# A change to a kernel

A Trainium2 kernel in raw Bass. Each change is traced through the code before it is run; then its result is given, and at the end why.

## The inputs

From the reference program:

~~~python
kernel_name = 'mk_decoder_preln_d4_seqx_r4_610c40'
~~~

The reference program's inputs, by name, type and shape:

~~~text
x: float32 [8, 256, 256]
ctx_1024: float32 [8, 256, 256]
mask_Bx1xSxS2_ik0: int32 [8, 1, 256, 256]
mask_Bx1xS2_ik0: int32 [8, 1, 256]
mask_BxS2_bk1: bool [8, 256]
L0_attn_in_proj_w: float32 [4864, 256]
L0_attn_in_proj_b: float32 [4864]
L0_attn_conv_w: float32 [2304, 4]
L0_attn_dt_bias: float32 [32]
L0_attn_A_log: float32 [32]
L0_attn_L: float32 [32, 15]
L0_attn_D: float32 [32]
L0_attn_norm_w: float32 [2048]
L0_attn_out_proj_w: float32 [256, 2048]
L0_attn_out_proj_b: float32 [256]
L0_xattn_Wq: float32 [256, 256]
L0_xattn_bq: float32 [256]
L0_xattn_Wk: float32 [256, 256]
L0_xattn_bk: float32 [256]
L0_xattn_Wv: float32 [256, 256]
L0_xattn_bv: float32 [256]
L0_xattn_Wo: float32 [256, 256]
L0_xattn_bo: float32 [256]
L0_ffn_gate_w: float32 [8, 256]
L0_ffn_gate_b: float32 [8]
L0_ffn_w1: float32 [8, 256, 256]
L0_ffn_b1: float32 [8, 256]
L0_ffn_w3: float32 [8, 256, 256]
L0_ffn_b3: float32 [8, 256]
L0_ffn_w2: float32 [8, 256, 256]
L0_ffn_b2: float32 [8, 256]
L0_ffn_ws1: float32 [512, 256]
L0_ffn_bs1: float32 [512]
L0_ffn_ws3: float32 [512, 256]
L0_ffn_bs3: float32 [512]
L0_ffn_ws2: float32 [256, 512]
L0_ffn_bs2: float32 [256]
L1_attn_Wq: float32 [256, 256]
L1_attn_Wk: float32 [256, 256]
L1_attn_Wv: float32 [256, 256]
L1_attn_Wo: float32 [256, 256]
L1_attn_bo: float32 [256]
L1_attn_w: float32 [16]
L1_attn_v: float32 [16]
L1_xattn_Wv: float32 [256, 256]
L1_xattn_Wk: float32 [256, 256]
L1_xattn_Wq: float32 [256, 256]
L1_xattn_Wo: float32 [256, 256]
L1_xattn_bo: float32 [256]
L1_ffn_w_gate: float32 [768, 256]
L1_ffn_w_up: float32 [768, 256]
L1_ffn_w_down: float32 [256, 768]
L2_attn_A: float32 [64]
L2_attn_B: float32 [64, 256]
L2_attn_C: float32 [256, 64]
L2_attn_D: float32 [256]
L2_attn_log_dt: float32 [256]
L2_ffn_switch_w: float32 [256, 8]
L2_ffn_switch_b: float32 [8]
L2_ffn_w1: float32 [8, 256, 1024]
L2_ffn_b1: float32 [8, 1024]
L2_ffn_w2: float32 [8, 1024, 256]
L2_ffn_b2: float32 [8, 256]
L3_attn_Wq: float32 [256, 256]
L3_attn_bq: float32 [256]
L3_attn_Wk: float32 [256, 256]
L3_attn_bk: float32 [256]
L3_attn_Wv: float32 [256, 256]
L3_attn_bv: float32 [256]
L3_attn_gamma: float32 [256]
L3_attn_beta: float32 [256]
L3_xattn_Wq: float32 [256, 512]
L3_xattn_Wkv: float32 [256, 1024]
L3_xattn_Wo: float32 [512, 256]
L3_xattn_ln_x_g: float32 [256]
L3_xattn_ln_x_b: float32 [256]
L3_xattn_ln_l_g: float32 [256]
L3_xattn_ln_l_b: float32 [256]
L3_xattn_ln_o_g: float32 [256]
L3_xattn_ln_o_b: float32 [256]
L3_ffn_gate_w: float32 [8, 256]
L3_ffn_we_gate: float32 [8, 256, 256]
L3_ffn_we_up: float32 [8, 256, 256]
L3_ffn_we_down: float32 [8, 256, 256]
L3_ffn_ws_gate: float32 [512, 256]
L3_ffn_ws_up: float32 [512, 256]
L3_ffn_ws_down: float32 [256, 512]
~~~

## The kernel

This version passes the check below. Parts that the changes do not touch are left out, as marked.

~~~python
from contextlib import ExitStack
import math
import numpy as np
import concourse.bass as bass
from concourse import mybir
P = 128
B, T, D = 8, 256, 256
N = B * T
NT = N // P
KD = D // P
TB = T // P
BLK = 512
# ... lines 13 to 81 left out
        nc, sig = self.nc, Signals(self.nc, tag)
# ... lines 83 to 98 left out
    sig = Signals(nc, tag)
# ... lines 100 to 119 left out
    sig = Signals(nc, tag)
# ... lines 121 to 194 left out
def routed(c, tag, top, F, gated, biases, renorm=False, capacity=None, shared=0, context=None):
    nc, w = c.nc, c.dram
    R, M, KINDS, SM = 8, F // P, 1 + gated, shared // P
    S = top * NT + R - 1
# ... lines 199 to 202 left out
    with ExitStack() as stack:
# ... lines 204 to 215 left out
        n_tiles, upto, before = sb("n_tiles", [P, R]), sb("upto", [P, R]), sb("before", [P, R])
# ... lines 217 to 248 left out
        sig = Signals(nc, tag)
# ... lines 250 to 262 left out
        with nc.Block() as block:
# ... lines 264 to 586 left out
            def _(dve):
# ... lines 588 to 632 left out
                ch.link(v.tensor_reduce(best[:, 0, :], prob[:], AX.X, ALU.max))
                v.tensor_tensor(prob[:], prob[:], bc(best[:, 0, :]), ALU.subtract).then_inc(sig("centred"), 1)
                dve.wait_ge(sig("exp"), 1)
                ch.link(v.tensor_reduce(wsum[:], prob[:], AX.X, ALU.add))
                ch.link(v.reciprocal(wsum[:], wsum[:]))
                ch.link(v.tensor_tensor(prob[:], prob[:], bc(wsum[:]), ALU.mult))
                for k in range(top):
                    ch.link(v.tensor_reduce(best[:, k, :], prob[:], AX.X, ALU.max))
                    ch.link(v.tensor_tensor(tmp[:], prob[:], bc(best[:, k, :]), ALU.is_equal))
                    ch.link(v.scalar_tensor_tensor(out=tmp[:], in0=tmp[:], scalar=-64.0, in1=each(iota[:, 0:R]), op0=ALU.mult, op1=ALU.add))
                    ch.link(v.tensor_reduce(wsum[:], tmp[:], AX.X, ALU.min))
# ... lines 644 to 662 left out
                for k in range(top):
                    ch.link(v.tensor_tensor(tmp[:], onehot[k][:], spot[:], ALU.mult))
                    ch.link(v.tensor_reduce(place[:, k, :], tmp[:], AX.X, ALU.add))
                v.tensor_copy(place_i[:], place[:]).then_inc(sig("place"), 1)
                ch.link(v.tensor_tensor(over[:], upto[:].unsqueeze(1).to_broadcast([P, S, R]), iota[:].unsqueeze(2).to_broadcast([P, S, R]), ALU.is_le))
                ch.link(v.tensor_reduce(owner[:], over[:], AX.X, ALU.add))
                ch.link(v.tensor_scalar(owner[:], owner[:], float(R - 1), None, ALU.min))
                v.tensor_copy(owner_i[:], owner[:]).then_inc(sig("owner"), 1)
                if capacity:
                    ch.link(v.tensor_scalar(spot[:], counted[:, 0:NT, :], float(capacity), None, ALU.is_lt))
                    for k in range(top):
                        ch.link(v.tensor_tensor(tmp[:], onehot[k][:], spot[:], ALU.mult))
                        ch.link(v.tensor_reduce(wsum[:], tmp[:], AX.X, ALU.add))
# ... lines 676 to 765 left out
def softmax_attention(c, tag, H, rows, MQ, KT, DV, kind, scale, norm=None):
# ... lines 767 to 779 left out
    n, S = len(items), len(items[0][1])
# ... lines 781 to 798 left out
    with ExitStack() as stack:
# ... lines 800 to 895 left out
        sig = Signals(nc, tag)
        with nc.Fori(0, B // ROWS) as turn:
            with nc.Block() as block:
# ... lines 899 to 1132 left out
                def _(dve):
# ... lines 1134 to 1181 left out
                    def maximum(g):
# ... lines 1183 to 1185 left out
                        if causal:
                            for e, (t, at, nk) in enumerate(items[i][1]):
                                last = vec.tensor_reduce(nm[:, i, e:e + 1], s[:, at:at + nk], AX.X, ALU.max, negate=True)
                        else:
                            last = vec.tensor_reduce(nm[:, i, :], s[:].rearrange("p (e s) -> p e s", e=S), AX.X, ALU.max, negate=True)
# ... lines 1191 to 1274 left out
def layer2_xattn(c):
    nc, w = c.nc, c.dram
    normalise(c, "n2x", c.x, dstT=c.xT)
    with ExitStack() as stack:
# ... lines 1279 to 1285 left out
        sig = Signals(nc, "L2x")
        with nc.Fori(0, B // ROWS) as turn:
            with nc.Block() as block:
# ... lines 1289 to 1350 left out
                def _(dve):
# ... lines 1352 to 1361 left out
                    for i, (r, t) in enumerate(items):
# ... lines 1363 to 1375 left out
                        vec.tensor_reduce(nmax[:, i:i + 1], scores[i % 3][:], AX.X, ALU.max, negate=True).then_inc(sig("max"), 1)
# ... lines 1377 to 1392 left out
def layer1_ffn(c):
    nc, w = c.nc, c.dram
    I = 768
# ... lines 1396 to 1401 left out
    with ExitStack() as stack:
# ... lines 1403 to 1432 left out
        sig = Signals(nc, "L1f")
        with nc.Block() as block:
# ... lines 1435 to 1531 left out
            def _(dve):
                ch = Chain(dve, sig("dve_chain"))
                vec = nc.vector
                absmax = lambda o, a: vec.tensor_reduce(o, a, AX.X, ALU.max, apply_absolute_value=True)
                def dequantise(n):
                    a = nat[n].rearrange("p a b -> p (a b)").rearrange("p (g i) -> p g i", i=32)
                    wide = lambda t: t[:].unsqueeze(2).to_broadcast([P, 48, 32])
                    ch.link(vec.tensor_reduce(bs[:], a, AX.X, ALU.max, apply_absolute_value=True))
# ... lines 1540 to 1551 left out
                def of_units(which, n):
                    dve.wait_ge(sig("seen"), (which + 1) * UNITS)
                    ch.link(vec.tensor_reduce(s[n][:, 0:1], unit_max[:, which, :], AX.X, ALU.max))
# ... lines 1555 to 1592 left out
                vec.tensor_reduce(s["mix"][:, 0:1], mx[:, 0, :], AX.X, ALU.max).then_inc(sig("maxima"), 1)
# ... lines 1594 to 1611 left out
                vec.tensor_reduce(s["out"][:, 0:1], mx[:, 1, :], AX.X, ALU.max).then_inc(sig("maxima"), 1)
# ... lines 1613 to 1630 left out
def layer2_attn(c):
    nc, w = c.nc, c.dram
    L, S = 64, 64
# ... lines 1634 to 1637 left out
    with ExitStack() as stack:
# ... lines 1639 to 1642 left out
        with ExitStack() as inner:
# ... lines 1644 to 1652 left out
            with nc.Block() as block:
# ... lines 1654 to 1664 left out
                def _(dve):
# ... lines 1666 to 1673 left out
                    for k in range(KD):
                        dve.wait_ge(sig("powers"), k + 1)
                        ch.link(vec.tensor_tensor(ex[k][:], ex[k][:], cm[:, k, :].unsqueeze(1).to_broadcast([P, L, S]), ALU.mult))
                        ch.link(vec.tensor_reduce(taps[:, k, :], ex[k][:], AX.X, ALU.add))
# ... lines 1678 to 1699 left out
        sig = Signals(nc, "L2a")
# ... lines 1701 to 1769 left out
def layer3_attn(c):
    nc, w = c.nc, c.dram
    H, DH = 16, 16
    SHIFT = 0.21
    with ExitStack() as stack:
# ... lines 1775 to 1790 left out
        sig = Signals(nc, "L3a")
        with nc.Block() as block:
# ... lines 1793 to 1877 left out
            def _(dve):
# ... lines 1879 to 1892 left out
                def normaliser(r):
# ... lines 1894 to 1900 left out
                    ch.link(vec.tensor_reduce(z[:], tmp[:, :, 0, :].rearrange("p t (h d) -> p t h d", h=H), AX.X, ALU.add))
# ... lines 1902 to 1946 left out
def layer0_xattn(c):
    nc, w = c.nc, c.dram
    H, DH, G = 16, 16, 4
# ... lines 1950 to 1971 left out
        sig = Signals(nc, "L0x_z")
# ... lines 1973 to 1983 left out
        sig = Signals(nc, "L0x")
# ... lines 1985 to 2110 left out
                        pool.wait_ge(sig("k"), r + 1)
                        for e in range(2):
                            own = lambda a: a.rearrange("p t (u e d) -> p t u e d", e=2, d=DH)[:, :, :, e, :]
                            last = nc.gpsimd.tensor_copy(own(k2[r % 2][:, :, e, :]), own(k[r % 2][:]))
                        last.then_inc(sig("k2"), 1)
                    for r in range(ROWS):
                        keys(r)
                @block.vector
                def _(dve):
                    vec = nc.vector
                    wide = lambda a: a[:].unsqueeze(1).to_broadcast([P, TB, D])
                    by_token = lambda bank: bank[:].rearrange("p (t d) -> p t d", t=TB)
                    flat = lambda a: a[:].rearrange("p t d -> p (t d)")
                    def raw_keys(r):
                        bank = d_ring.take(dve)
                        d_ring.empty(vec.tensor_tensor(rk[:], by_token(bank), wide(bk), ALU.add))
                        dve.wait_ge(d_ring.emptied, d_ring.n_out)
                        vec.tensor_scalar(ek[:], rk[:], 0.0, None, ALU.min).then_inc(sig("k_min"), 1)
                    def keys(r):
                        dve.wait_ge(sig("exp_k"), r + 1)
                        vec.scalar_tensor_tensor(out=flat(k[r % 2]), in0=flat(rk), scalar=0.0, in1=flat(ek),
                                                 op0=ALU.max, op1=ALU.add).then_inc(sig("k"), 1)
                    def divide(r):
                        dve.wait_ge(sig("inverse"), KD * (r + 1))
                        dve.wait_ge(sig("weighted"), STEPS * (r + 1))
                        for t in range(TB):
                            ts = slice(t * P, (t + 1) * P)
                            vec.tensor_tensor(cT[:, :, ts], acc[t][:, 0:D].rearrange("p (m t) -> p m t", m=KD), den[r % 2][:, :, ts],
                                              ALU.mult).then_inc(sig("cT"), 1)
                    def denominators(r):
                        bank, d = d_ring.take(dve), den[r % 2]
                        d_ring.empty(vec.tensor_tensor(d[:], q[r % 2][:], bank[:].rearrange("p (m t) -> p m t", m=KD), ALU.mult))
                        dve.wait_ge(d_ring.emptied, d_ring.n_out)
                        vec.tensor_scalar(d[:], d[:], 1e-6, None, ALU.add).then_inc(sig("den"), 1)
                    def invert(r, m):
                        dve.wait_ge(sig("den"), r + 1)
                        d = den[r % 2][:, m, :]
                        vec.reciprocal(d, d).then_inc(sig("inverse"), 1)
                    def add(r):
                        bank = d_ring.take(dve)
                        if r:
                            dve.wait_ge(sig("added"), r)
                        d_ring.empty(vec.tensor_tensor(y[:], by_token(bank), wide(bo), ALU.add))
                        dve.wait_ge(d_ring.emptied, d_ring.n_out)
                        xr = c.x[:, bass.ts(row_of(r), TB), :]
                        vec.tensor_tensor(xr, xr, y[:], ALU.add).then_inc(sig("added"), 1)
                    def masks(u):
                        if u >= 2:
                            dve.wait_ge(sig("weighted"), u - 1)
                        for d in range(G):
                            bank = s_ring.take(dve)
                            s_ring.empty(vec.tensor_tensor(att[(u % 2) * G + d][:], bank[:, 0:3 * P], causal[:], ALU.mult))
                    raw_keys(0)
                    keys(0)
                    for u in range(total):
                        r, gi = divmod(u, STEPS)
                        if gi == 3 and r + 1 < ROWS:
                            raw_keys(r + 1)
                        masks(u)
                        if gi == 0:
                            if r:
                                divide(r - 1)
                            denominators(r)
                        if gi in (1, 2):
                            invert(r, gi - 1)
                        if gi == 2 and r:
                            add(r - 1)
                        if gi == 3 and r + 1 < ROWS:
                            keys(r + 1)
                    divide(ROWS - 1)
                    add(ROWS - 1)
            sig.clear()
        sig.close()
def layer0_attn(c):
    nc, w = c.nc, c.dram
    H, HD, DI, KC = 32, 64, 2048, 4
    MH = H * 16 // P
    MX = 18
    NPX, NPH = MX // 2, H // 2
    PAIRS = B * NPH
# ... lines 2191 to 2198 stand in the diff
    FIRST, LAST = -NPH, PAIRS + 6
    def items_at(s):
        rho, a = s // NPH + 1, s % NPH
        keys = [("F", s - 1, 0)] if s % 2 == 1 and 0 <= s - 1 < PAIRS else []
        if rho < B:
            keys += [("N", 0, 0), ("N", 0, 1)] if s == FIRST else []
            keys += [(what, rho, n) for what, n in A_AT.get(a, [])]
            keys += [("N", n, k) for n in BLOCK_AT.get(a, []) for k in range(KD)] if rho == 0 else []
        if a == 1 and 1 <= rho <= B:
            keys += [("XT", rho - 1, p) for p in (6, 7, 8)]
        if a == 3 and rho >= 2:
            keys.append(("SS", rho - 2, 0))
        if a % GRP == 2 and 0 <= s - 6 and s - 6 < PAIRS:
            keys.append(("O", (s - 6) // GRP, 0))
        if a % GRP == 3 and 0 <= s + 1 < PAIRS:
            keys.append(("E", s + 1, 0))
            keys += [("Z", s + 1, 0), ("Z", s + 3, 0)]
        return keys
    steps = range(FIRST, LAST)
    order = [key for s in steps for key in items_at(s)]
    index = {key: i for i, key in enumerate(order)}
    by_act = lambda key: key[0] in ("N", "D", "X", "XT", "Z", "E")
    n_emptied = {key: sum(by_act(other) == by_act(key) for other in order[:i + 1]) for i, key in enumerate(order)}
    xt = [a[:].rearrange("p a b -> p (a b)").rearrange("p (t e) -> p t e", t=TB) for a in (c.ctx, c.ctxT)]
    with ExitStack() as stack:
        sb = c.tiles(stack, "L0a")
        wd = sb("wd", [P, 2, KD, MH * P])
        wout = sb("wout", [P, DI // P, D])
        norm = sb("norm", [P, DI // P])
        bz, bx, bd = sb("bz", [P, DI // P]), sb("bx", [P, MX]), sb("bd", [P, 2, MH])
        conv = sb("conv", [P, MX, KC])
        lcol, nega, dtb = sb("lcol", [P, MH]), sb("nega", [P, MH]), sb("dtb", [P, MH])
        dh, bo = sb("dh", [P, H]), sb("bo", [P, D])
        pick, pick8 = sb("pick", [P, 2, P]), sb("pick8", [P, GRP, P])
        um, vm, near = sb("um", [P, T]), sb("vm", [P, P]), sb("near", [P, 3, P])
        ones, tiny = near[:, 1, :], sb("tiny", [P, 1])
        row = lambda n: w[n].rearrange("(a n) -> a n", a=1)
        first_consts = [(bx[:], w["L0a_bx"]), (conv[:], w["L0a_conv"]), (bd[:], w["L0a_bd"]), (lcol[:], w["L0a_l"]), (dtb[:], w["L0a_dtb"]),
                        (nega[:], w["L0a_alog"])]
        late_consts = [(norm[:], w["L0a_norm"]), (bz[:], w["L0a_bz"]), (dh[:], row("L0a_d").to_broadcast([P, H])),
                       (bo[:], row("L0a_bo").to_broadcast([P, D])), (pick[:], w["L0a_pick"]), (pick8[:], w["L0a_pick8"]), (um[:], w["L0a_u"]),
                       (vm[:], w["L0a_v"]), (near[:, 0:2, :], w["tri_strict_ones"][:, 0:2, :]), (near[:, 2, :], w["tri_strict_ones"][:, 0, :])]
        wx = [sb(f"wx{i}", [P, KD, 2 * P]) for i in range(3)]
        wz = [sb(f"wz{i}", [P, KD, GRP * P]) for i in range(2)]
        zT, yzT = sb("zT", [P, NZ, T]), sb("yzT", [P, NY, T])
        xc = [sb(f"xc{i}", [P, 2, KC - 1 + T]) for i in range(3)]
        xf = [sb(f"xf{i}", [P, 2, T]) for i in range(4)]
        bc = sb("bc", [P, 2, T])
        pre, sp = sb("pre", [P, 2, MH, T]), sb("sp", [P, 2, MH, T])
        gcT = sb("gcT", [P, MH, T])
        R, R8 = ([sb(f"{n}{i}", [P, MH, k]) for i in range(2)] for n, k in (("R", T), ("R8", P)))
        nb, coef = ([sb(f"{n}{i}", [P, TB, H]) for i in range(2)] for n in ("nb", "coef"))
        qk = [sb(f"qk{i}", [P, 3 * P]) for i in range(2)]
        gend = sb("gend", [P, MH])
        rise = [sb(f"rise{i}", [P, GRP, P]) for i in range(2)]
        qdiag, dtmp = sb("qdiag", [P, TB]), sb("dtmp", [P, TB, P])
        ru = [sb(f"ru{i}", [P, 2, T]) for i in range(2)]
        ex = [sb(f"ex{i}", [P, 2, T]) for i in range(3)]
        xs = [sb(f"xs{i}", [P, TB, T]) for i in range(2)]
        source_w, xw = [sb(f"source_w{i}", [P, H]) for i in range(2)], [sb(f"xw{i}", [P, T]) for i in range(2)]
        far = [sb(f"far{i}", [P, 2, P]) for i in range(2)]
        sum_sq, sq = sb("sum_sq", [P, 2 * T]), [sb(f"sq{i}", [P, 2 * T]) for i in range(2)]
        yacc = sb("yacc", [P, TB, D])
        ss = sb("ss", [P, TB, 4])
        stats, mv, rstd = sb("stats", [P, NT, 6]), sb("mv", [P, NT, 2]), sb("rstd", [P, NT, 3])
        normed = lambda n, j: xs[j // 2][:, j % 2, :] if n == 3 else (yzT if n == 1 else zT)[:, j, :]
        sig = Signals(nc, "L0a")
        with nc.Block() as block:
            rv = Ring(sig, "rv", c.banks[0:2])
            rs = Ring(sig, "rs", c.banks[2:4])
            y_bank = c.banks[4]
            emptied_by = lambda key: sig("misc_emptied_act" if by_act(key) else "misc_emptied_dve")
            bank_of = lambda key: c.banks[5 + index[key] % 3]
            chunk = lambda rho, p: NPX * rho + p
            def taken(eng, key):
                eng.wait_ge(emptied_by(key), n_emptied[key])
            def turned_out(eng, key):
                eng.wait_ge(sig("misc"), index[key] + 1)
                return bank_of(key)
            @block.sync
            def _(sync):
                sync.dma_start(c.x[:, 0:4, :], c.dram["x"][:, 0:4, :]).then_inc(sig("x_first"), 16)
                for s in steps:
                    for what, rho, n in items_at(s):
                        if what == "X":
                            q = chunk(rho, n)
                            if q >= 3:
                                sync.wait_ge(sig("misc"), index[("X", *divmod(q - 3, NPX))] + 1)
# ... lines 2287 to 2290 left out
                    if s == FIRST + 5:
                        for n in range(1, NBLK):
                            sync.dma_start(c.x[:, 4 * n:4 * n + 4, :], c.dram["x"][:, 4 * n:4 * n + 4, :]).then_inc(sig("x_others"), 16)
                        for to, come_from in late_consts:
                            sync.dma_start(to, come_from).then_inc(sig("late_consts"), 16)
# ... lines 2296 to 2307 left out
            def _(pe):
# ... lines 2309 to 2324 left out
                def project(rho, p):
                    bank, x, q = claim(("X", rho, p)), rows_of(rho), chunk(rho, p)
# ... lines 2327 to 2342 left out
                def turn(rho, p):
                    bank = claim(("XT", rho, p))
# ... lines 2345 to 2349 left out
                def inner(rho, _):
                    bank = claim(("QK", rho, 0))
# ... lines 2352 to 2354 left out
                def turn_rows(what, rho, t):
                    bank = claim((what, rho, t))
                    pe.wait_ge(sig("direct" if what == "TU" else "offset"), rho + 1)
                    for m in range(MH):
                        last = tp(bank[:, m * P:(m + 1) * P], (pre if what == "TU" else sp)[:, 1, m, t * P:(t + 1) * P], c.ident[:])
# ... lines 2360 to 2417 left out
                def values(g):
# ... lines 2419 to 2422 left out
                    if i % 2 == 0:
                        taken(pe, ("XT", r, i // 2 + 1))
# ... lines 2425 to 2436 left out
                for s in steps:
# ... lines 2438 to 2441 left out
                    if s == -2:
                        pe.wait_ge(sig("late_consts"), 16 * len(late_consts))
                    if s % 2 == 0 and 0 <= s + 2 < PAIRS:
                        picks(s + 2)
                    for what, rho, n in items_at(s):
                        if what in ("TU", "TN"):
                            turn_rows(what, rho, n)
                        else:
                            {"N": turn_x, "X": project, "D": decays, "XT": turn, "QK": inner, "Z": gate, "O": output, "SS": squares, "F": across, "E": rises}[what](rho, n)
            @block.scalar
            def _(act):
# ... lines 2453 to 2477 left out
                def decays(rho, n):
# ... lines 2479 to 2484 left out
                    if n == 2 and rho:
                        taken(act, ("TU", rho - 1, 1))
# ... lines 2487 to 2500 left out
                def biased(rho, p):
                    key, q = ("X", rho, p), chunk(rho, p)
# ... lines 2503 to 2508 left out
                def first_tap(rho, p):
                    q = chunk(rho, p)
                    taken(act, ("X", rho, p))
                    if q >= 4:
                        rho_, p_ = divmod(q - 4, NPX)
                        if p_:
                            turned_out(act, ("XT", rho_, p_))
# ... lines 2516 to 2519 left out
                def silu(rho, p):
                    q = chunk(rho, p)
                    act.wait_ge(sig("conv"), 2 * (q + 1))
                    if p == 0 and rho:
                        turned_out(act, ("QK", rho - 1, 0))
                    a((bc if p == 0 else xf[q % 4])[:], xf[q % 4][:], ACT.Silu).then_inc(sig("silu"), 1)
                def take_x(rho, p):
                    key = ("XT", rho, p)
# ... lines 2528 to 2557 left out
                for s in steps:
# ... lines 2559 to 2564 left out
                    if s == -1:
                        act.wait_ge(sig("late_consts"), 16 * len(late_consts))
# ... lines 2567 to 2573 left out
                    if rho < B:
                        for what, n in A_AT.get(at, []):
                            if what == "D":
                                decays(rho, n)
                            if what == "X":
                                biased(rho, n)
                                first_tap(rho, n)
                            if what == "XT":
# ... lines 2582 to 2619 left out
            def _(pool):
# ... lines 2621 to 2634 left out
                for s in steps:
                    if s % NPH == 3 and s // NPH + 1 < B:
                        scale_steps(s // NPH + 1)
                    if s == FIRST + 10:
                        pool.wait_ge(sig("late_consts"), 16 * len(late_consts))
# ... lines 2640 to 2646 left out
            def _(dve):
# ... lines 2648 to 2667 left out
                def values(n):
# ... lines 2669 to 2671 left out
                    taken(dve, ("XT", r, p))
# ... lines 2673 to 2730 left out
                def scan(rho):
                    g = R[rho % 2]
                    dve.wait_ge(sig("steps"), rho + 1)
                    for m in range(MH):
                        for t in range(TB):
                            first, end = t * P, (t + 1) * P - 1
                            back = lambda a: a[:, m, first:end][:, ::-1]
                            after = lambda a: a[:, m, first + 1:end + 1][:, ::-1]
                            last = vec.tensor_tensor_scan(back(gcT), ones[:, 0:P - 1], after(g), 0.0, ALU.mult, ALU.subtract)
                    ch.link(last)
                    ch.link(vec.tensor_tensor(gend[:], g[:, :, P], gcT[:, :, P], ALU.subtract))
                heads = lambda bank: bank[:].rearrange("p (h j) -> p h j", j=16)[:, :, 0]
                def products(rho):
                    key = ("QK", rho, 0)
                    bank = turned_out(dve, key)
                    blocks = bank[:, 0:3 * P].rearrange("p (k t) -> p k t", k=3)
                    ch.link(vec.tensor_tensor(dtmp[:], blocks[:, 0:3:2, :], c.ident[:].unsqueeze(1).to_broadcast([P, TB, P]), ALU.mult))
                    empty(vec.tensor_tensor(qk[rho % 2][:].rearrange("p (k t) -> p k t", k=3), blocks, near[:], ALU.mult), key)
                    taken(dve, key)
                    ch.link(vec.tensor_reduce(qdiag[:], dtmp[:], AX.X, ALU.add))
                def direct(rho):
                    for t in range(TB):
                        key = ("TU", rho, t)
                        bank = turned_out(dve, key)
                        empty(vec.tensor_scalar(coef[rho % 2][:, t, :], heads(bank), qdiag[:, t:t + 1], None, ALU.mult), key)
                    taken(dve, ("TU", rho, TB - 1))
                    vec.tensor_tensor(coef[rho % 2][:], coef[rho % 2][:], dh[:].unsqueeze(1).to_broadcast([P, TB, H]), ALU.add).then_inc(sig("coef"), 1)
                def levels(rho):
                    dve.wait_ge(sig("logs"), 2 * rho + 1)
                    ch.link(vec.scalar_tensor_tensor(out=f(sp[:, 0]), in0=f(sp[:, 0]), scalar=math.log(1e-9), in1=f(pre[:, 0]), op0=ALU.max, op1=ALU.min))
                    ch.link(vec.tensor_tensor(f(R[rho % 2][:]), f(sp[:, 0]), f(gcT[:]), ALU.add))
                    vec.tensor_tensor(R8[rho % 2][:], R[rho % 2][:, :, P:T], gend[:].unsqueeze(2).to_broadcast([P, MH, P]), ALU.add).then_inc(sig("R"), 1)
                def offset(rho):
                    dve.wait_ge(sig("logs"), 2 * rho + 2)
                    vec.tensor_tensor(f(sp[:, 1]), f(sp[:, 1]), f(gcT[:]), ALU.subtract).then_inc(sig("offset"), 1)
                def biases(rho):
                    for t in range(TB):
                        key = ("TN", rho, t)
                        bank = turned_out(dve, key)
                        empty(vec.tensor_copy(nb[rho % 2][:, t, :], heads(bank)), key)
                    taken(dve, ("TN", rho, TB - 1))
                    vec.sem_inc(sig("nb"), 1)
                def output(q):
                    key = ("O", q, 0)
                    bank = turned_out(dve, key)[:].rearrange("p (t d) -> p t d", t=TB)
                    empty(vec.tensor_copy(yacc[:], bank) if q % 4 == 0 else vec.tensor_tensor(yacc[:], yacc[:], bank, ALU.add), key)
                    taken(dve, key)
                def mean_square(r):
                    key = ("SS", r, 0)
                    bank = turned_out(dve, key)
                    empty(vec.tensor_scalar(ss[:, :, 1], bank[:, 0:TB], 1.0 / DI, 1e-5, ALU.mult, ALU.add), key)
                    taken(dve, key)
                    vec.sem_inc(sig("mean_sq"), 1)
                def finish(r):
                    dve.wait_ge(sig("rms"), r + 1)
                    for t in range(TB):
                        last = vec.scalar_tensor_tensor(out=yacc[:, t, :], in0=yacc[:, t, :], scalar=ss[:, t, 3:4], in1=bo[:], op0=ALU.mult, op1=ALU.add)
                    ch.link(last)
                    xr = c.x[:, r * TB:(r + 1) * TB, :]
                    vec.tensor_tensor(xr, xr, yacc[:], ALU.add)
                for i in range(3):
                    vec.memset(xc[i][:, :, 0:KC - 1], 0.0).then_inc(sig("pads"), 1)
                vec.memset(gcT[:].rearrange("p m (b t) -> p m b t", b=TB)[:, :, :, P - 1], 0.0)
                vec.memset(tiny[:], 1e-37).then_inc(sig("tiny"), 1)
                dve.wait_ge(sig("pads"), 3)
                dve.wait_ge(sig("x_first"), 16)
                variance(range(4))
                dve.wait_ge(sig("rstd"), 1)
                normalised(0)
                dve.wait_ge(sig("first_consts"), 16 * len(first_consts))
                vec.tensor_tensor(bd[:, 0, :], bd[:, 0, :], lcol[:], ALU.mult).then_inc(sig("bd"), 1)
                vec.tensor_tensor(bd[:, 1, :], bd[:, 1, :], dtb[:], ALU.add).then_inc(sig("bd"), 1)
                for s in steps:
                    rho, at = s // NPH + 1, s % NPH
                    if 0 <= s + 2 < PAIRS:
                        masked_rows(s + 2)
                    if 2 <= s <= PAIRS + 1:
                        gated(s - 2)
                    if 0 <= s < PAIRS:
                        attend(s)
                    if s % 2 == 0 and 0 <= s < PAIRS:
                        values(s // 2)
                    if s % 2 == 1 and 0 <= s - 1 < PAIRS:
                        across(s - 1)
                    if at == 3 and rho >= 2:
                        mean_square(rho - 2)
                    if rho < B:
                        if at == 1:
                            magnitude(rho, 0)
                            magnitude(rho, 1)
                        if at == 3 and rho == 0:
                            dve.wait_ge(sig("a"), 1)
# ... lines 2823 to 2834 stand in the diff
                            direct(rho)
                        if at == 11:
                            offset(rho)
                            levels(rho)
                        if at == 12:
                            biases(rho)
                        if at in CONV_AT:
                            convolve(rho, CONV_AT[at])
                        if at == 11 and rho == 0:
                            dve.wait_ge(sig("rstd"), 2)
                            for n in range(1, NBLK):
                                if n == 2:
                                    turned_out(dve, ("N", 0, KD - 1))
                                normalised(n)
                    if at % GRP == 2 and 0 <= s - 6 < PAIRS:
                        output((s - 6) // GRP)
                    if at == 4 and rho >= 2:
                        finish(rho - 2)
        sig.clear()
        sig.close()
def pack(inputs):
    i = {k: np.asarray(v) for k, v in inputs.items()}
    a = {}
    def rows(w):
        s = w.shape
        return np.ascontiguousarray(np.moveaxis(w.reshape(*s[:-2], s[-2] // P, P, s[-1]), -3, -2))
    def cols(v):
        return np.ascontiguousarray(np.swapaxes(v.reshape(*v.shape[:-1], v.shape[-1] // P, P), -1, -2))
    tok = lambda v: np.ascontiguousarray(v.reshape(NT, P, D).transpose(1, 0, 2))
    tr = lambda v: np.swapaxes(v, -1, -2)
    a["x"], a["ctx"] = tok(i["x"]), tok(i["ctx_1024"])
    a["ident"] = np.eye(P, dtype=np.float32)
    a["spare_ids"] = (np.arange(P)[:, None] + P * np.arange(SPARE // P)[None, :]).astype(np.float32)
    a["row_ids"] = (SPARE + np.arange(P)[:, None, None] + N * np.arange(2)[None, :, None] + P * np.arange(NT)[None, None, :]).astype(np.float32)
    earlier = (np.arange(P)[:, None] < np.arange(P)[None, :]).astype(np.float32)
    a["tri_strict_ones"] = np.stack([earlier, np.ones((P, P), np.float32)], 1)
    spread = lambda v: np.broadcast_to(v[:, None, :], (v.shape[0], P, v.shape[1]))
    def experts(tag, gate, ups, down, biases=None, down_b=None):
        parts = [rows(u).reshape(8, P, -1) for u in ups] + [rows(down).reshape(8, P, -1)]
        if biases:
            parts += [cols(b) for b in biases] + [spread(down_b)]
        a[f"{tag}_gate"], a[f"{tag}_w"] = rows(gate), np.concatenate(parts, 2)
    def shared(tag, ups, down):
        a[f"{tag}_s_up"], a[f"{tag}_s_down"] = np.stack([rows(u) for u in ups], 1), rows(down)
    experts("L0f", i["L0_ffn_gate_w"].T, [tr(i["L0_ffn_w1"]), tr(i["L0_ffn_w3"])], tr(i["L0_ffn_w2"]),
            [i["L0_ffn_b1"], i["L0_ffn_b3"]], i["L0_ffn_b2"])
    shared("L0f", [i["L0_ffn_ws1"].T, i["L0_ffn_ws3"].T], i["L0_ffn_ws2"].T)
    a["L0f_gate_b"] = i["L0_ffn_gate_b"]
    a["L0f_s_b"] = np.stack([cols(i["L0_ffn_bs1"]), cols(i["L0_ffn_bs3"])], 1)
    a["L0f_s_down_b"] = i["L0_ffn_bs2"]
    experts("L2f", i["L2_ffn_switch_w"], [i["L2_ffn_w1"]], i["L2_ffn_w2"], [i["L2_ffn_b1"]], i["L2_ffn_b2"])
    a["L2f_gate_b"] = i["L2_ffn_switch_b"]
    experts("L3f", i["L3_ffn_gate_w"].T, [tr(i["L3_ffn_we_gate"]), tr(i["L3_ffn_we_up"])], tr(i["L3_ffn_we_down"]))
    shared("L3f", [i["L3_ffn_ws_gate"].T, i["L3_ffn_ws_up"].T], i["L3_ffn_ws_down"].T)
    pack_attention(i, a, rows, cols, tr)
    return {k: np.ascontiguousarray(v) for k, v in a.items()}
def pack_attention(i, a, rows, cols, tr):
    t = np.arange(P)
    dist = np.abs(t[:, None] - t[None, :])
    dist1 = np.abs(P + t[:, None] - np.arange(T)[None, :])
    a["twin"] = (t[:, None] // 16 % 2 == np.arange(2)).astype(np.float32)
    a["distance"] = np.concatenate([dist, dist1], 1).astype(np.float32)
    a["future_neg"] = np.where(t[None, :] > t[:, None], -1e36, 0.0).astype(np.float32)
    a["L1a_wq"], a["L1a_wk"] = rows(i["L1_attn_Wq"]), rows(i["L1_attn_Wk"])
    a["L1a_wv"], a["L1a_wo"] = rows(i["L1_attn_Wv"]), rows(i["L1_attn_Wo"])
    a["L1a_bo"], a["L1a_w"], a["L1a_v"] = i["L1_attn_bo"], i["L1_attn_w"], i["L1_attn_v"]
    a["L1x_wq"], a["L1x_wk"] = rows(i["L1_xattn_Wq"].T), rows(i["L1_xattn_Wk"].T)
    a["L1x_wv"], a["L1x_wo"] = rows(i["L1_xattn_Wv"].T), rows(i["L1_xattn_Wo"].T)
    a["L1x_bo"] = i["L1_xattn_bo"]
    a["mask_pairs"] = i["mask_Bx1xSxS2_ik0"].reshape(B, TB, P, T).transpose(0, 2, 1, 3)
    a["mask_keys"] = i["mask_Bx1xS2_ik0"]
    a["mask_bool"] = i["mask_BxS2_bk1"].reshape(B, 1, T)
    a["L3x_wq"], a["L3x_wo"] = rows(i["L3_xattn_Wq"]), rows(i["L3_xattn_Wo"])
    a["L3x_wk"], a["L3x_wv"] = rows(i["L3_xattn_Wkv"][:, :512]), rows(i["L3_xattn_Wkv"][:, 512:])
    a["L3x_ln"] = np.stack([cols(i[f"L3_xattn_ln_{n}"]) for n in ("l_g", "l_b", "x_g", "x_b")], 1)
    a["L3x_og"], a["L3x_ob"] = i["L3_xattn_ln_o_g"], i["L3_xattn_ln_o_b"]
    for n in ("up", "gate", "down"):
        o, k = i[f"L1_ffn_w_{n}"].shape
        a[f"L1f_{n}"] = i[f"L1_ffn_w_{n}"].reshape(o // P, P, k).transpose(1, 0, 2)
    a["L2a_c"] = i["L2_attn_C"].reshape(KD, P, 64).transpose(1, 0, 2)
# ... lines 2915 to 2973 left out
        sig = Signals(nc, "last")
# ... lines 2975 to 2992 left out
~~~

## The check

Each version is built for the chip and then run in the instruction-level simulator with its race detector on. The run must end, and the outputs must be finite and agree with the reference within bounds. A version can fail by a data race, a semaphore race, a deadlock, NaN or inf, wrong values, a read of memory that it has not written, or a refusal by the build. The simulator fills memory that was never written with NaN and refuses most reads of bytes that still belong to an earlier tile.

## Change 1, to the kernel above

~~~diff
--- before.py
+++ after.py
@@ -2191,8 +2191,8 @@
     GRP = 4
     NZ, NY = 7, 6
     A_AT = {0: [("D", 0), ("D", 1)], 1: [("D", 2), ("D", 3)], 4: [("X", 0), ("X", 1)], 5: [("X", 2)], 8: [("X", 3), ("X", 4)],
-            9: [("X", 5), ("QK", 0), ("XT", 1), ("XT", 2)], 10: [("TU", 0), ("TU", 1)], 12: [("X", 6), ("X", 7), ("TN", 0), ("TN", 1)],
-            13: [("X", 8), ("XT", 3), ("XT", 4), ("XT", 5)]}
+            9: [("XT", 1), ("X", 5), ("QK", 0), ("XT", 2)], 10: [("TU", 0), ("TU", 1)],
+            12: [("X", 6), ("XT", 3), ("X", 7), ("TN", 0), ("TN", 1)], 13: [("XT", 4), ("X", 8), ("XT", 5)]}
     CONV_AT = {4: 0, 5: 1, 6: 2, 8: 3, 9: 4, 10: 5, 12: 6, 13: 7, 14: 8}
     SILU_AT = {7: (0, 1, 2), 11: (3, 4, 5), 15: (6, 7, 8)}
     BLOCK_AT = {13: (1, 2), 14: (3,)}
@@ -2823,12 +2823,13 @@
                             ch.link(vec.tensor_scalar(nega[:], nega[:], -1.0, None, ALU.mult))
                         if at == 3:
                             softplus(rho)
+                        if at == 4 and rho == 0:
+                            dve.wait_ge(sig("late_consts"), 16 * len(late_consts))
+                        if at == 4:
+                            scan(rho)
                         if at == 6 and rho == 0:
                             dve.wait_ge(sig("x_others"), 16 * (NBLK - 1))
                             variance(range(4, NT))
-                            dve.wait_ge(sig("late_consts"), 16 * len(late_consts))
-                        if at == 7:
-                            scan(rho)
                         if at == 9:
                             products(rho)
                         if at == 10:
~~~

### Trace

1. Hunks. A_AT: step 9 goes from X5, QK, XT1, XT2 to XT1, X5, QK, XT2. Step 12 gains XT3 between X6 and X7. Step 13 goes from X8, XT3, XT4, XT5 to XT4, X8, XT5. This alters `order`, `index`, `n_emptied`, `bank_of` (banks 5 to 7), the PE and ACT sequences, and the values of sync's waits on "misc". Second hunk: DVE `scan(rho)` moves from at 7 to at 4, and the `late_consts` wait moves from at 6 to at 4 for rho 0. It touches gcT, gend, R, `ones`, "steps" and "late_consts".

2. Completeness of the key set: XT1 and XT2 are at 9, XT3 at 12, XT4 and XT5 at 13, and 6 to 8 still come from `if a == 1`. X0 to X8, QK, TU and TN each appear once. No dictionary lookup loses its key.

3. Do the emptying counts still match the engines' sequence? `n_emptied` counts ACT keys in `order`. ACT walks `for what, n in A_AT.get(at, [])`, so its D, X and XT sequence follows the new table just as PE's does through `items_at`. At step 9 the DVE keys are F (from rho 1 on) then QK, matching `across(s - 1)` before `products(rho)`. At 12 they are TN0 and TN1, as in `biases`. At 13, F stays first. Z and E occur only at a%4==3, outside the changed steps, so the counts agree.

4. Where chunk q-4 has an XT (its `p_` is not 0), ACT's `first_tap` holds xf[q % 4] until XT of q-4 is turned. For rho 0: X5 waits XT1, which now precedes X5 on PE. X6 waits XT2, turned at step 9. X7 waits XT3, now just before it at 12. X8 waits XT4, now just before it at 13. In the old order the awaited XT1 came after X5; now each comes before its X, so ACT's wait is met earlier. For rho 1, X0 is q=9 and waits XT(0,5) from the previous step 13. X1 is q=10 and waits XT(0,6), issued at a=1. Neither moved later.

5. Is the source ready when a turn is issued earlier? XT1 at 9 needs silu of chunk 1, in SILU_AT 7. XT3 at 12 needs chunk 3, and XT4 at 13 needs chunk 4, both in SILU_AT 11. ACT's silu of 5 waits "conv" 12; convolve(5) is at DVE step 10. For its source, XT3 on PE at 12 therefore waits on nothing later than ACT step 11 and DVE step 10. The body of `turn` after its claim is left out.

6. Bank cycle check with three banks. Step 9: XT1, X5, QK, XT2. XT2 reuses XT1's bank, emptied by `take_x`, which ACT reaches before X5. Step 12: X6, XT3, X7, TN0, TN1. TN0 reuses X6's bank, TN1 reuses XT3's. ACT empties X6, then XT3, then X7; none waits on TN. At 13, after F, XT4, X8 and XT5 follow; XT5 takes F's bank, emptied by DVE `across`. No wait points to a later PE item. The claim's own lines are not shown.

7. Does an earlier XT3 overwrite a live destination? `xt` is the two views of c.ctx and c.ctxT, each 4096 floats per partition, that is TB by 2048, a whole batch's turned x. XT1 and XT2 of the same rho were already written at step 9, so XT3 at 12 enters no earlier phase. The guard inside `take_x` is out of view.

8. The late wait at FIRST+4: does sync issue those DMAs without needing DVE past it? They are issued at `s == FIRST + 5`. Up to there sync sees X0, X1, X2, and `if q >= 3` skips their waits. No Z exists yet because s+1 is negative. The count is 16 times ten, the full total, so all ten have landed, as the Trainium skill's DMA page requires. `ones` is in `near`, which is in `late_consts`; the wait stands above the first scan. Products at 9 and later readers remain behind it.

9. Scan inputs. `dve.wait_ge(sig("steps"), rho + 1)` is kept. Pool runs `scale_steps` at s%16==3, at the head of its step; DVE's `softplus(rho)` is at 3, ahead of scan at 4. So the producer does not need DVE beyond step 3 by this path. Pool's other work in steps up to 2 is left out; slack shrinks from four steps to one.

10. WAR on gcT and gend. Besides `scan` itself, which reads gcT to form gend, the printed readers are `levels` and `offset` of rho-1 at step 11, all DVE, seven steps or more before the write at 4, with waits between. R[rho % 2] is only read by scan, and `levels` still rewrites it at 11. Softplus and magnitude scratch is not touched by scan. Convolve 0 at step 4 follows, using xc and xf, which are disjoint.

11. `variance(range(4, NT))` stays below its `x_others` wait at 6, so removing the adjacent late wait uncovers nothing there.

12. No fault was found. The riskiest new access is scan's reading of `ones` and R three steps sooner; the `late_consts` wait at 4 and the "steps" wait close it. The remaining doubt is a cycle through unseen pool or ACT lines. The forecast is a pass.

Verdict before the run: it passes the check (chance of passing: 87 in 100).

### Result

The version passed the check. It also gave the right result on a Trainium2 chip.

## Why change 1 passed

A near version failed with a data race:

~~~text
RaceCondition: Single-core race (core 0)
READ(L0a_near) without proper synchronization with prior op WRITE(L0a_near) that updates L0a_late_consts to 144, but this READ only waited on L0a_late_consts >= 0. The prior op is SDMA packets on HWDGE queue of SP (qSPDynamicHW) engines 0,1,2,3,4,5,6,7,8,9,10,11,12,13,14,15 (#17 on engine 0).
Prior Instruction I-69 :  SP DMACopy out=[dt.float32@L0a_near_set:[[384, 128], [1, 256]]] in=[dt.float32@in_tri_strict_ones_set:[[256, 128], [1, 256]]] queue=qSPDynamicHW mode=Copy oob_is_err=True cce_op=AluOpType.bypass single_packet=False ant_dge_precooked=True  update:S[L0a_late_consts]+=16
[cut]
~~~

From that version to this one:

~~~diff
--- before.py
+++ after.py
@@ -2824,4 +2824,6 @@
                         if at == 3:
                             softplus(rho)
+                        if at == 4 and rho == 0:
+                            dve.wait_ge(sig("late_consts"), 16 * len(late_consts))
                         if at == 4:
                             scan(rho)
@@ -2829,5 +2831,4 @@
                             dve.wait_ge(sig("x_others"), 16 * (NBLK - 1))
                             variance(range(4, NT))
-                            dve.wait_ge(sig("late_consts"), 16 * len(late_consts))
                         if at == 9:
                             products(rho)
~~~

The place most easily broken is `scan(rho)` at step 4. It reads `ones[:, 0:P - 1]`, and `ones` is `near[:, 1, :]`, filled by the DMA `(near[:, 0:2, :], w["tri_strict_ones"][:, 0:2, :])`. SP issues the late constants only at `s == FIRST + 5`, so being earlier in DVE's stream proves nothing. The line that keeps it right is `dve.wait_ge(sig("late_consts"), 16 * len(late_consts))`, now ahead of the first scan. The list has ten entries, so the wait asks for 160.

The near version already ran `scan(rho)` at step 4 but kept that wait at step 6. Its message names the write to `L0a_near` that brings the semaphore to 144, which is the ninth entry (9 × 16), and a read that had waited for `>= 0`. The reader's instruction is cut off; it is likely the first `tensor_tensor_scan`.

The deciding rule is in the DMA skill page: only the full completion count shows that the data has landed. In the message, the read had waited for none of that count. The A_AT reordering keeps the counts consistent, because `order`, PE and ACT all take it from the same table.

The trace in hindsight. Step 8 decided it: a wait for all ten DMAs, 160, stands before the first scan, and SP reaches their issue without a printed wait on DVE. Step 12 names the access that the near version raced on.

Step 10, "R[rho % 2] is only read by scan", is false as worded: `levels` also reads `R[rho % 2][:, :, P:T]` to form R8. Its "seven steps or more" is exactly nine, from step 11 to step 4 of the next rho.

Step 7 argues from XT1 and XT2 to XT3's columns, which does not follow; the guard is left out. Steps 3 and 6 put F first at step 13, which is false for rho 0: `s - 1` is negative there, so no F exists and XT5 takes TN1's bank, which DVE also empties. Step 3 also omits the N keys of step 13 for rho 0. Steps 5, 6, 9 and 10 rest partly on left-out lines. The pass settles their doubts for the simulator, and the chip gave the right result.

To carry over. When a DVE read of DMA-loaded constants is moved to an earlier step, check that the wait for the full DMA count moves ahead of it, tracing aliases such as `ones` back to the buffer that the DMA fills.
